# A change to a kernel

A Trainium2 kernel in raw Bass. Each change is traced through the code before it is run; then its result is given, and at the end why.

## The kernel

This version passes the check below. Parts that the changes do not touch are left out, as marked.

~~~python
from contextlib import ExitStack
import concourse.bass as bass
from concourse import mybir
F32 = mybir.dt.float32
F32R = mybir.dt.float32r
ALU = mybir.AluOpType
ACT = mybir.ActivationFunctionType
AX_X = mybir.AxisListType.X
P = 128
BANK = 512
FIRST = 4
EPS = 1e-5
class SbufMap:
    def __init__(self, nc, offset):
        self.nc, self.at = nc, offset
    def tensor(self, name, shape, dtype=F32):
        size = 4
        for n in shape[1:]:
            size *= n
        got = self.nc.alloc_sbuf_tensor_at(name, shape, dtype, offset=self.at)
        self.at += (size + 31) // 32 * 32
        assert self.at <= self.nc.sbuf_usable_end, name
        return got
def as_f32(tile):
    return tile.bitcast(F32)
def interleave(big, small, lead, rate):
# ... lines 27 to 29 left out
    while big or small:
        order += small[:rate]
        del small[:rate]
# ... lines 33 to 59 stand in the diff
    for b in range(4):
        under = SbufMap(nc, place.at)
# ... lines 62 to 64 left out
    q_hi, q_lo, k_hi, k_lo = ([place.tensor(f"{name}0", [P, L], F32R)] for name in ("q_hi", "q_lo", "k_hi", "k_lo"))
    for name, tiles in (("q_hi", q_hi), ("q_lo", q_lo), ("k_hi", k_hi), ("k_lo", k_lo)):
# ... lines 67 to 70 left out
    q32 = place.tensor("q32", [P, L])
    v_raw = place.tensor("v_raw", [P, JB, P])
    assert place.at == shared["nt_at"] + 8 * L * 4
# ... lines 74 to 83 stand in the diff
    first_rstd = [place.tensor(f"first_rstd{k}", [P, 1]) for k in range(FIRST)]
    first_neg_mean = [place.tensor(f"first_neg_mean{k}", [P, 1]) for k in range(FIRST)]
    first_shift = [place.tensor(f"first_shift{k}", [P, 1]) for k in range(FIRST)]
    gamma_col = place.tensor("gamma_col", [P, 1])
    stats = [place.tensor(f"stats{b}", [P, 12]) for b in range(2)]
    mean_var = [place.tensor(f"mean_var{b}", [P, 2]) for b in range(2)]
# ... lines 90 to 99 left out
    scores, attended = shared["scores"], shared["attended"]
# ... lines 101 to 107 stand in the diff
    s_negmean = sem("s_negmean")
    s_q32, s_qhi, s_qlo = sem("s_q32"), sem("s_qhi"), sem("s_qlo")
# ... lines 110 to 112 left out
    s_pthi, s_ptlo = sem("s_pthi"), sem("s_ptlo")
# ... lines 114 to 122 stand in the diff
    s_f_n = [sem(f"s_f_n{k}") for k in range(FIRST)]
    s_turn, s_hi, s_lo = shared["s_turn"], shared["s_hi"], shared["s_lo"]
    first_n = shared["first_n"]
# ... lines 126 to 128 left out
    def quarter_in(h, n, j, parity, lag):
        back = (j - lag) // JB
        at = (j - lag) % JB
        if isinstance(h, int) and h + back < 0 or isinstance(h, int) and h + back >= heads:
            return None
# ... lines 134 to 142 stand in the diff
        slot(heads - 1, (heads - 1) * JB, 1, False, True)
        return heads, heads * JB
    def sync(sp):
        def rows_of(h):
            return bass.ts(h, P)
        def load_x(h):
            sp.dma_start(x_raw[:], x[rows_of(h), :]).then_inc(s_x_in, 16)
        def load_k(h):
            sp.dma_start(k_raw[:], ctx[rows_of(h), :]).then_inc(s_k_in, 16)
# ... lines 152 to 154 left out
        def load_v_native(h, parity):
# ... lines 156 to 163 stand in the diff
            for pair in range(2):
# ... lines 165 to 168 left out
        def send_gain(h, half):
            sp.wait_ge(s_gain, h * 2 + half + 1)
            sp.dma_start(scratch[bass.ds(h * 2 + half, 1), :].rearrange("a (p j) -> (a p) j", p=P),
# ... lines 172 to 186 stand in the diff
            known = isinstance(h, int)
            if not first:
                gather(h - 1, n - JB, 1, 1 - parity)
# ... lines 190 to 205 stand in the diff
        load_v(0)
        for tile, dram in shared["loads"]:
            sp.dma_start(tile, dram).then_inc(s_pre, 16)
# ... lines 209 to 212 left out
        load_v_native(0, 0)
# ... lines 214 to 239 stand in the diff
            nc.gpsimd.tensor_tensor(q_scale[b][:], var_scaled[b][:], minus_half[:], ALU.pow).then_inc(s_qscale, 1)
            pool.wait_ge(s_negmean, h + 1)
            pool.wait_ge(s_qscale, h + 1)
            nc.gpsimd.tensor_tensor(q_shift[b][:], neg_mean[b][:], q_scale[b][:], ALU.mult).then_inc(s_qshift, 1)
        def low_keys(h, b):
            pool.wait_ge(s_khi, h + 1)
            nc.gpsimd.tensor_tensor(k_lo[b][:], k_raw[:], as_f32(k_hi[b][:]), ALU.subtract).then_inc(s_klo, 1)
# ... lines 247 to 255 stand in the diff
            count, half, q, _, parity = quarter
            keys = slice(*QUARTER_KEYS[q])
            pool.wait_ge(s_pthi, count + 1)
            nc.gpsimd.tensor_tensor(pt_lo[2 * parity + half][:, :, keys, :], pt[2 * parity + half][:, :, keys, :],
# ... lines 260 to 270 stand in the diff
            pool.wait_ge(s_f_rstd, k + 1)
# ... lines 272 to 290 stand in the diff
                    first_factor(0)
        nc.gpsimd.memset(minus_half[:], -0.5).then_inc(s_const, 1)
        nc.gpsimd.memset(shared["zero_col"][:], 0.0).then_inc(s_const, 1)
        nc.gpsimd.memset(ident[:], 0.0).then_inc(s_const, 1)
        pool.wait_ge(s_const, 3)
        nc.gpsimd.affine_select(out=ident[:], in_=ident[:], compare_op=ALU.not_equal, fill=1.0, base=0,
                                pattern=[[-1, P]], channel_multiplier=1).then_inc(s_const, 1)
# ... lines 298 to 300 left out
        for j in range(JB):
# ... lines 302 to 319 stand in the diff
        def high_probs(quarter):
            if quarter is None:
                return
            count, half, q, head, parity = quarter
            if q == 0:
                act.wait_ge(s_gather[half], head * GATHERS + GATHERS)
            if not (isinstance(head, int) and head < 1):
                act.wait_ge(s_pv, count - (JB - 1))
            nc.scalar.activation(hi[half][q][:], pt[2 * parity + half][:, :, slice(*QUARTER_KEYS[q]), :],
                                 ACT.Copy).then_inc(s_pthi, 1)
        def load_x(h):
            act.dma_start(x_raw[:], x[rows_of(h), :]).then_inc(s_x_in, 16)
        def load_k(h):
            act.dma_start(k_raw[:], ctx[rows_of(h), :]).then_inc(s_k_in, 16)
        def load_v(h):
            act.dma_start(v_raw[:, 0:SPLIT, :], ctx_t[rows_of(h), 0:SPLIT * P].rearrange("p (b d) -> p b d", d=P)
                         ).then_inc(s_v_in, 16)
# ... lines 337 to 345 stand in the diff
                act.wait_ge(s_blocks, s - 1)
            nc.scalar.activation(probs[j % 2][:], scores[j % 2][:], ACT.Exp, bias=neg_max[:, j:j + 1],
                                 accum_out=row_sum[b][:, j:j + 1]).then_inc(s_exp, 1)
        def queries(h, b):
            act.wait_ge(s_qshift, h + 1)
            if not (isinstance(h, int) and h == 0):
                act.wait_ge(s_qlo, h)
# ... lines 353 to 383 left out
        def slot(h, n, parity, first, last):
            known = isinstance(h, int)
            more = not (known and h + 2 >= heads)
            for j in range(JB):
# ... lines 388 to 403 left out
                if j == 5 and more:
                    act.wait_ge(s_q32, h + 2)
                    load_x(h + 2)
                if j == 5 and not first:
# ... lines 408 to 421 stand in the diff
                if last and j == 7:
# ... lines 423 to 427 left out
        def first_high(u):
            act.wait_ge(s_turn, u + 1)
            nc.scalar.activation(shared["nt_hi"][first_place(u)], first_turned[u % 2], ACT.Copy).then_inc(s_hi, 1)
        for j in range(4):
            high_probs(quarter_in(h, n, j, 0, HIGH_LAG))
            if j == 1:
                normalise_first(1)
# ... lines 435 to 446 stand in the diff
            if not (isinstance(s, int) and s < 2):
                pe.wait_ge(s_exp, s - 1)
            queries = slice(j * P, (j + 1) * P)
            for i, (q, k) in enumerate(((q_hi, k_hi), (q_hi, k_lo), (q_lo, k_hi))):
                if j == 0 and i == 0:
                    pe.wait_ge(s_qhi, h + 1)
# ... lines 453 to 457 left out
                for c in range(2):
                    last = mm(scores[j % 2][:, c * BANK:(c + 1) * BANK], q[b][:, queries],
                              k[b][:, c * BANK:(c + 1) * BANK], start=(i == 0), stop=(i == 2))
            last.then_inc(s_scores, 1)
        def attended_products(quarter):
# ... lines 463 to 465 left out
            at = 2 * b + half
            pe.wait_ge(s_ptlo, count + 1)
            if q == 0:
                if half == 0:
# ... lines 470 to 476 stand in the diff
                    v = v_lo if i == 2 else v_hi
                    moved = pt_lo[at][:, :, key, :] if i == 1 else hi[half][q][:, :, key - first_key, :]
# ... lines 479 to 482 left out
            ins.then_inc(s_pv, 1)
# ... lines 484 to 496 left out
        pe.wait_ge(s_const, 4)
        h, n = over_heads(pe, slot)
        for j in range(JB):
            attended_products(quarter_in(h, n, j, 0, LAG))
# ... lines 501 to 515 stand in the diff
            nc.vector.tensor_reduce(neg_max[:, j:j + 1], scores[j % 2][:], AX_X, ALU.max,
# ... lines 517 to 523 left out
        def statistics(h, b, c):
            if c == 0:
                dve.wait_ge(s_x_in, h * 16 + 16)
            nc.vector.bn_stats(stats[b][:, 6 * c:6 * c + 6],
                               x_raw[:, c * BANK:(c + 1) * BANK]).then_inc(s_stat, 1)
        def variance(h, b):
            nc.vector.bn_aggr(mean_var[b][:], stats[b][:]).then_inc(s_stats, 1)
            dve.wait_ge(s_stats, h + 1)
            nc.vector.tensor_scalar(neg_mean[b][:], mean_var[b][:, 0:1], -1.0, None, ALU.mult).then_inc(s_negmean, 1)
            nc.vector.tensor_scalar(var_scaled[b][:], mean_var[b][:, 1:2], EPS, float(P),
                                    ALU.add, ALU.mult).then_inc(s_var, 1)
        def inverse_sums(h, half, b):
# ... lines 536 to 541 stand in the diff
                nc.vector.bn_stats(stats[k % 2][:, 6 * c:6 * c + 6],
                                   first_n[k][:, c * BANK:(c + 1) * BANK]).then_inc(s_f_stat, 1)
            dve.wait_ge(s_f_stat, 2 * k + 2)
            nc.vector.bn_aggr(first_mean_var[k][:], stats[k % 2][:]).then_inc(s_f_stats, 1)
            dve.wait_ge(s_f_stats, k + 1)
            nc.vector.tensor_scalar(first_neg_mean[k][:], first_mean_var[k][:, 0:1], -1.0, None,
                                    ALU.mult).then_inc(s_f_var, 1)
            nc.vector.tensor_scalar(first_var_eps[k][:], first_mean_var[k][:, 1:2], EPS, None,
                                    ALU.add).then_inc(s_f_var, 1)
        def low_first(u):
            dve.wait_ge(s_hi, u + 1)
            at = first_place(u)
# ... lines 554 to 560 stand in the diff
                    dve.wait_ge(s_stat, h * 2 + 4)
                if j == 0 and not first:
# ... lines 563 to 570 stand in the diff
                    inverse_sums(h, 0, parity)
                if j in (0, 1) and not last:
# ... lines 573 to 603 stand in the diff
    groups = tiles // GT
    KB = D // P
    E = shared["w2_raw"].shape[2]
# ... lines 607 to 612 left out
    w2_both = shared["w2_both"]
    w2_raw, b1_col, b2_row = shared["w2_raw"], shared["b1_col"], shared["b2_row"]
    place = SbufMap(nc, shared["end"])
    home = shared["first_n"]
# ... lines 617 to 622 left out
    low, after = SbufMap(nc, place.at), SbufMap(nc, place.at)
    hidden = [place.tensor(f"hidden{b}", [P, BANK]) for b in range(2)]
# ... lines 625 to 637 stand in the diff
    logit_part = place.tensor("logit_part", [P, GT, E])
    logits = place.tensor("logits", [P, GT, E])
# ... lines 640 to 645 left out
    assert place.at <= shared["top_at"]
    work, lt_ps, l_ps, y_ps = (shared[name] for name in ("work", "lt_ps", "l_ps", "y_ps"))
# ... lines 648 to 654 stand in the diff
    s_squares, s_nhi, s_nlo = sem("s_squares"), sem("s_nhi"), sem("s_nlo")
# ... lines 656 to 665 left out
    s_y, s_yadd = [sem(f"s_y{b}") for b in range(2)], sem("s_yadd")
# ... lines 667 to 674 left out
    def gathered(k):
# ... lines 676 to 684 stand in the diff
    v_ready = len(chunks)
    chunks += [(u_raw[:, k, :], u_hi[:, k, :], u_lo[:, k, :]) for k in range(RB)]
    def chunks_at(e):
        return range(2 * e + 1, min(2 * e + 3, len(chunks)))
    def weights_loaded(eng, n):
        if n == 0:
            eng.wait_ge(shared["s_w1_low"], 16 * len(shared["w1_low_loads"]))
        if n in shared["w1_high_firsts"]:
            eng.wait_ge(shared["s_w1_high"][shared["w1_high_firsts"].index(n)], 16)
        if n == KB:
            eng.wait_ge(shared["s_v_all"], 16 * len(shared["v_loads"]))
        if n == v_ready:
# ... lines 697 to 703 stand in the diff
                sp.wait_ge(s_out[b], g * 32 + (i // 4) * 16)
            sp.dma_start(result[b][:], x1[bass.ts(g * GT + i // 2, P), i % 2 * BANK:(i % 2 + 1) * BANK]
                         ).then_inc(s_res[b], 16)
# ... lines 707 to 718 left out
        def spread_alpha(g, r):
# ... lines 720 to 723 left out
            for e in range(2):
                sp.dma_start(alpha_wide[r % 2][64 * e:64 * e + 64, :],
                             alphas[bass.ds(g * E + (2 * r + e), 1), :].rearrange("a n -> (a n)")
# ... lines 727 to 746 stand in the diff
            for r in range(RB):
                spread_alpha(g, r)
            store(g, 0)
            for i in range(1, 5):
                if not last and i < 3:
                    gather(g, i + 1)
                store(g, i)
# ... lines 754 to 760 stand in the diff
            sp.wait_ge(s_out[b], groups * 32)
    def gpsimd(pool):
# ... lines 763 to 788 stand in the diff
                                 bias=b1_col[:, e:e + 1]).then_inc(s_relu, 1)
            act.wait_ge(s_relu, g * KB + (e + 1))
            nc.scalar.activation(ht_hi[e % 2][:], hidden[e % 2][:], ACT.Copy).then_inc(s_hhi, 1)
        def high_gated(g, r):
            act.wait_ge(s_gated, g * RB + (r + 1))
            nc.scalar.activation(gt_hi[:, r, :], gated[:, r, :], ACT.Copy).then_inc(s_ghi, 1)
        def high_n(g, k):
            if k == 0:
                act.wait_ge(s_v, g * RB + RB)
            act.wait_ge(s_n_in[k], g * GATHERS + GATHERS)
            nc.scalar.activation(tokens_of(nt_hi, k), gathered(k), ACT.Copy).then_inc(s_nhi, 1)
        def slot(g, first, last):
# ... lines 801 to 807 stand in the diff
            act.wait_ge(s_centred, g + 1)
            nc.scalar.activation(e_logits[:], centred[:], ACT.Exp).then_inc(s_exp, 1)
            act.wait_ge(s_at_turn, g + 1)
            nc.scalar.activation(alpha_t[:], lt_ps[0:GT * E, 0:P], ACT.Copy).then_inc(s_at, 1)
            for r in range(RB):
                high_gated(g, r)
# ... lines 814 to 823 stand in the diff
        def hidden_products(g, e):
            def product(k, i):
                if k == 0 and i == 0:
                    if e == 0 and isinstance(g, int) and g == 0:
                        pe.wait_ge(s_lo, LEAD)
# ... lines 829 to 919 left out
    def low_weights(n, dve):
        raw, hi, lo = chunks[n]
        dve.wait_ge(s_whi, n + 1)
        nc.vector.tensor_tensor(lo, raw, as_f32(hi), ALU.subtract).then_inc(s_wlo, 1)
    def vector_first(dve):
        dve.wait_ge(s_w2, 1)
        nc.vector.tensor_tensor(w2_both[:, :, E:2 * E], w2_raw[:], as_f32(w2_both[:, :, 0:E]),
                                ALU.subtract).then_inc(s_w2, 1)
# ... lines 928 to 943 stand in the diff
        def turn_squares(g, k, first):
# ... lines 945 to 949 left out
            nc.vector.transpose(away[k][:].rearrange("p (m c) -> p m c", c=32), home[k][:]).then_inc(s_squares, 1)
# ... lines 951 to 980 left out
        def add_residual(g, i):
            dve.wait_ge(s_y[i % 2], g * GT + (i // 2 + 1))
            dve.wait_ge(s_res[i % 4], g * 32 + (i // 4 * 16 + 16))
            nc.vector.tensor_tensor(result[i % 4][:], y_ps[i % 2], result[i % 4][:],
                                    ALU.add).then_inc(s_yadd, 1)
        def slot(g, first, last):
            for e in range(KB):
# ... lines 988 to 990 left out
                if e in STATISTICS_AT and not last:
                    k = STATISTICS_AT.index(e)
                    statistics(g, k)
                    dve.wait_ge(s_stat, g * (2 * GT) + (2 * k + 2))
                if e in NORMALISED_AT and not last:
                    normalise(g, NORMALISED_AT.index(e))
                if e in SQUARES_AT and not last:
                    turn_squares(g, SQUARES_AT.index(e), first)
                low_hidden(g, e)
# ... lines 1000 to 1005 stand in the diff
            low_gated(g, 1)
# ... lines 1007 to 1009 left out
            for i in range(2 * GT):
                add_residual(g, i)
# ... lines 1012 to 1022 stand in the diff
    place = SbufMap(nc, (nc.sbuf_base + 31) // 32 * 32)
    shared = {
        "w2_raw": place.tensor("w2_raw", [P, KB, E]),
        "w2_both": place.tensor("w2_both", [P, KB, 2 * E], F32R),
        "b1_col": place.tensor("b1_col", [P, KB]),
        "b2_row": place.tensor("b2_row", [P, E]),
        "ident": place.tensor("ident", [P, P]),
# ... lines 1030 to 1045 left out
    shared["first_n"] = [place.tensor(f"first_n{k}", [P, D]) for k in range(FIRST)]
# ... lines 1047 to 1063 left out
    with ExitStack() as stack:
        def sem(name):
# ... lines 1066 to 1074 stand in the diff
        attended = shared["attended"] = [psum(f"attended{b}", [P, BANK]) for b in range(2)]
        halves = [slice(c * BANK, (c + 1) * BANK) for c in range(2)]
        shared["turned"] = [tile[:] for tile in spare]
        shared["spare"] = [tile[:].rearrange("p k n -> p (k n)") for tile in spare]
        shared["work"] = [scores[1][:, half] for half in halves]
# ... lines 1080 to 1110 stand in the diff
    from concourse.bass_utils import run_bass_kernel_spmd
    x = np.asarray(inputs["x"])
    ctx = np.asarray(inputs["ctx_2048"])
    B, S, D = x.shape
    heads = B * S // P
    U, V = np.asarray(inputs["L0_ffn_U"]), np.asarray(inputs["L0_ffn_V"])
    experts, _, rank = U.shape
    ctx_t = ctx.reshape(heads, P, 2, 2, D // P, P // 4).transpose(0, 5, 3, 2, 4, 1)
# ... lines 1119 to 1134 left out
    args = [nc.dram_tensor(name, a.shape, mybir.dt.from_np(a.dtype), kind="ExternalInput").ap()
            for name, a in arrays.items()]
    args.append(nc.dram_tensor("out", (B * S, D), F32, kind="ExternalOutput").ap())
# ... lines 1138 to 1140 left out
~~~

## The check

Each version is built for the chip and then run in the instruction-level simulator with its race detector on. The run must end, and the outputs must be finite and agree with the reference within bounds. A version can fail by a data race, a semaphore race, a deadlock, NaN or inf, wrong values, a read of memory that it has not written, or a refusal by the build. The simulator fills memory that was never written with NaN and refuses most reads of bytes that still belong to an earlier tile.

## Change 1, to the kernel above

~~~diff
--- before.py
+++ after.py
@@ -33,27 +33,26 @@
         order += big[:1]
         del big[:1]
     return order
-def attention(nc, sem, x, ctx, ctx_t, gamma, x1, scratch, shared):
+def attention(nc, sem, x, ctx, ctx_t, gamma, att, x1, scratch, shared):
     rows, L = x.shape
     heads = rows // P
     JB = L // P
     HALF = JB // 2
-    SPLIT = 5
+    SPLIT = 6
     NAT = JB - SPLIT
     QB = 4
     SB = P // QB
     LAG = 12
     LOW_LAG = 10
     HIGH_LAG = 9
-    QUARTER_KEYS = ((0, 1), (1, 2), (2, 3), (3, 5))
+    QUARTER_KEYS = ((0, 1), (1, 2), (2, 4), (4, 6))
     assert L == 2 * BANK and HALF * P == BANK
     place = SbufMap(nc, shared["loaded_at"])
     pb = [place.tensor(f"pb{b}", [P, QB * JB, HALF, SB]) for b in range(2)]
     hi = [[place.tensor(f"pt_hi{b}_{q}", [P, QB, hi_k - lo_k, P], F32R) for q, (lo_k, hi_k) in
            enumerate(QUARTER_KEYS)] for b in range(1)]
     top = SbufMap(nc, shared["top_at"])
-    x1_out = [top.tensor(f"x1_out{b}", [P, BANK]) for b in range(2)]
-    hi.append([(top if q < 2 else place).tensor(f"pt_hi1_{q}", [P, QB, hi_k - lo_k, P], F32R)
+    hi.append([(top if q < 3 else place).tensor(f"pt_hi1_{q}", [P, QB, hi_k - lo_k, P], F32R)
                for q, (lo_k, hi_k) in enumerate(QUARTER_KEYS)])
     assert place.at == shared["loaded_end"]
     pt, pt_lo = [], []
@@ -74,10 +73,10 @@
     v_hi = [place.tensor(f"v_hi{b}", [P, SPLIT, P], F32R) for b in range(2)]
     v_lo = [place.tensor(f"v_lo{b}", [P, SPLIT, P], F32R) for b in range(2)]
     v_nat = [place.tensor(f"v_nat{b}", [P, NAT, P]) for b in range(2)]
-    x_res = place.tensor("x_res", [P, L])
+    x_half = place.tensor("x_half", [P, BANK])
     probs = [place.tensor(f"probs{b}", [P, L]) for b in range(2)]
-    gain_row = [place.tensor(f"gain_row{b}", [P, BANK]) for b in range(2)]
-    scaled = [place.tensor(f"scaled{b}", [P, BANK]) for b in range(2)]
+    gain_row = place.tensor("gain_row", [P, BANK])
+    att_out = [place.tensor(f"att_out{b}", [P, BANK]) for b in range(2)]
     first_in_order = [place.tensor("first_in_order0", [P, L])] + shared["first_n"][:FIRST - 1]
     first_mean_var = [place.tensor(f"first_mean_var{k}", [P, 2]) for k in range(FIRST)]
     first_var_eps = [place.tensor(f"first_var_eps{k}", [P, 1]) for k in range(FIRST)]
@@ -101,7 +100,7 @@
     first_turned = shared["turned"]
     s_gamma = sem("s_gamma")
     s_x_in, s_k_in, s_v_in, s_vn_in = sem("s_x_in"), sem("s_k_in"), sem("s_v_in"), sem("s_vn_in")
-    s_res_in = [sem(f"s_res_in{b}") for b in range(2)]
+    s_res_in = sem("s_res_in")
     s_pre = shared["s_pre"]
     s_stat, s_stats, s_var, s_qscale, s_qshift = (sem("s_stat"), sem("s_stats"), sem("s_var"), sem("s_qscale"),
                                                   sem("s_qshift"))
@@ -114,9 +113,9 @@
     s_pv = shared["s_pv"]
     s_inv, s_gain = sem("s_inv"), sem("s_gain")
     s_gain_out = [sem(f"s_gain_out{b}") for b in range(2)]
-    s_gain_in = [sem(f"s_gain_in{b}") for b in range(2)]
-    s_scaled, s_added = sem("s_scaled"), shared["s_added"]
-    s_x1, s_const = shared["s_x1"], shared["s_const"]
+    s_gain_in, s_scaled, s_added = sem("s_gain_in"), sem("s_scaled"), sem("s_added")
+    s_att_out = shared["s_att_out"]
+    s_att, s_const = shared["s_att"], shared["s_const"]
     s_f_in = [sem(f"s_f_in{k}") for k in range(FIRST)]
     s_f_stat, s_f_stats, s_f_var, s_f_rstd = sem("s_f_stat"), sem("s_f_stats"), sem("s_f_var"), sem("s_f_rstd")
     s_f_shift = sem("s_f_shift")
@@ -134,9 +133,9 @@
         return n + (j - lag), at // 4, at % 4, h + back, (parity + back) % 2
     def over_heads(eng, slot):
         slot(0, 0, 0, True, False)
-        for h in range(1, 4):
+        for h in range(1, FIRST + 2):
             slot(h, h * JB, h % 2, False, False)
-        with eng.Fori(2, heads // 2 - 1) as pair:
+        with eng.Fori(FIRST // 2 + 1, heads // 2 - 1) as pair:
             slot(pair * 2, pair * (2 * JB), 0, False, False)
             slot(pair * 2 + 1, pair * (2 * JB) + JB, 1, False, False)
         slot(heads - 2, (heads - 2) * JB, 0, False, False)
@@ -156,8 +155,8 @@
             sp.dma_start(v_nat[parity][:], ctx_t[rows_of(h), SPLIT * P:].rearrange("p (b d) -> p b d", d=P)
                          ).then_inc(s_vn_in, 16)
         def load_residual(h, b):
-            half = slice(b * BANK, (b + 1) * BANK)
-            sp.dma_start(x_res[:, half], x[rows_of(h), half]).then_inc(s_res_in[b], 16)
+            sp.wait_ge(s_added, h * 2 + b)
+            sp.dma_start(x_half[:], x[rows_of(h), b * BANK:(b + 1) * BANK]).then_inc(s_res_in, 16)
         def gather(h, n, half, parity):
             sp.wait_ge(s_blocks, n + 4 * half + 4)
             dst = pt[2 * parity + half]
@@ -172,15 +171,21 @@
                           gain[half][:]).then_inc(s_gain_out[half], 16)
         def spread_gain(h, half):
             sp.wait_ge(s_gain_out[half], h * 16 + 16)
-            sp.dma_start(gain_row[half][:], scratch[bass.ds(h * 2 + half, 1), :].rearrange("a n -> (a n)")
-                          .partition_broadcast(P)).then_inc(s_gain_in[half], 16)
-        def store_x1(h, b):
-            sp.wait_ge(s_added, h * 2 + b + 1)
-            sp.dma_start(x1[rows_of(h), b * BANK:(b + 1) * BANK], x1_out[b][:]).then_inc(s_x1[b], 16)
+            sp.wait_ge(s_scaled, h * 2 + half)
+            sp.dma_start(gain_row[:], scratch[bass.ds(h * 2 + half, 1), :].rearrange("a n -> (a n)")
+                         .partition_broadcast(P)).then_inc(s_gain_in, 16)
+        def store_attended(h, b):
+            if isinstance(h, int) and h < FIRST:
+                sp.wait_ge(s_added, h * 2 + b + 1)
+                dst = x1
+            else:
+                sp.wait_ge(s_att_out, h * 2 + b + 1)
+                dst = att
+            sp.dma_start(dst[rows_of(h), b * BANK:(b + 1) * BANK], att_out[b][:]).then_inc(s_att[b], 16)
         def load_first(n):
             sp.wait_ge(s_scores, n)
             for b in range(2):
-                sp.wait_ge(s_x1[b], 16 * len(first_n))
+                sp.wait_ge(s_att[b], 16 * len(first_n))
             for k, tile in enumerate(first_n):
                 sp.dma_start(tile[:], x1[bass.ts(k, P), :]).then_inc(s_f_in[k], 16)
         def slot(h, n, parity, first, last):
@@ -190,16 +195,19 @@
             if last:
                 load_first(n)
             if not (known and h < 3):
-                store_x1(h - 3, 1)
+                store_attended(h - 3, 1)
+            if known and 2 <= h < FIRST + 2:
+                spread_gain(h - 2, 1)
+                load_residual(h - 2, 1)
             if not first:
                 send_gain(h - 1, 1)
-                spread_gain(h - 1, 0)
             gather(h, n, 0, parity)
             if not (known and h < 2):
-                store_x1(h - 2, 0)
+                store_attended(h - 2, 0)
             send_gain(h, 0)
-            if not first:
-                spread_gain(h - 1, 1)
+            if known and 1 <= h < FIRST + 1:
+                spread_gain(h - 1, 0)
+                load_residual(h - 1, 0)
         load_x(0)
         load_k(0)
         sp.dma_start(gamma_col[:], gamma.rearrange("a b -> (a b)").partition_broadcast(P)).then_inc(s_gamma, 16)
@@ -214,26 +222,20 @@
         h, n = over_heads(sp, slot)
         gather(h - 1, n - JB, 1, 1)
         send_gain(h - 1, 1)
-        spread_gain(h - 1, 0)
-        store_x1(h - 3, 1)
-        load_residual(h - 2, 1)
+        store_attended(h - 3, 1)
         sp.wait_ge(s_gather[0], heads * GATHERS)
         for tile, dram in shared["w1_low_loads"]:
             sp.dma_start(tile, dram).then_inc(shared["s_w1_low"], 16)
-        store_x1(h - 2, 0)
-        load_residual(h - 1, 0)
-        sp.wait_ge(s_scaled, h * 2 - 2)
-        spread_gain(h - 1, 1)
+        store_attended(h - 2, 0)
         sp.wait_ge(s_gather[1], heads * GATHERS)
         for k, (tile, dram) in enumerate(shared["w1_high_loads"]):
             sp.dma_start(tile, dram).then_inc(shared["s_w1_high"][k], 16)
-        store_x1(h - 2, 1)
-        load_residual(h - 1, 1)
-        store_x1(h - 1, 0)
+        store_attended(h - 2, 1)
+        store_attended(h - 1, 0)
         sp.wait_ge(s_pv, n)
         for tile, dram in shared["v_loads"]:
             sp.dma_start(tile, dram).then_inc(shared["s_v_all"], 16)
-        store_x1(h - 1, 1)
+        store_attended(h - 1, 1)
     def gpsimd(pool):
         def scale_of_queries(h, b):
             pool.wait_ge(s_var, h + 1)
@@ -247,9 +249,6 @@
         def low_values(h, b):
             pool.wait_ge(s_vhi, h + 1)
             nc.gpsimd.tensor_tensor(v_lo[b][:], v_raw[:, 0:SPLIT, :], as_f32(v_hi[b][:]), ALU.subtract).then_inc(s_vlo, 1)
-        def low_queries(h, b):
-            pool.wait_ge(s_qhi, h + 1)
-            nc.gpsimd.tensor_tensor(q_lo[b][:], q32[:], as_f32(q_hi[b][:]), ALU.subtract).then_inc(s_qlo, 1)
         def low_probs(quarter):
             if quarter is None:
                 return
@@ -260,11 +259,8 @@
                                     as_f32(hi[half][q][:]), ALU.subtract).then_inc(s_ptlo, 1)
         def add_residual(h, b):
             pool.wait_ge(s_scaled, h * 2 + b + 1)
-            pool.wait_ge(s_res_in[b], h * 16 + 16)
-            if not (isinstance(h, int) and h == 0):
-                pool.wait_ge(s_x1[b], h * 16)
-            nc.gpsimd.tensor_tensor(x1_out[b][:], x_res[:, b * BANK:(b + 1) * BANK], scaled[b][:],
-                                    ALU.add).then_inc(s_added, 1)
+            pool.wait_ge(s_res_in, (h * 2 + b) * 16 + 16)
+            nc.gpsimd.tensor_tensor(att_out[b][:], att_out[b][:], x_half[:], ALU.add).then_inc(s_added, 1)
         def first_factor(k):
             pool.wait_ge(s_f_var, 2 * k + 2)
             nc.gpsimd.tensor_tensor(first_rstd[k][:], first_var_eps[k][:], minus_half[:], ALU.pow).then_inc(s_f_rstd, 1)
@@ -272,19 +268,15 @@
             nc.gpsimd.tensor_tensor(first_shift[k][:], first_neg_mean[k][:], first_rstd[k][:],
                                     ALU.mult).then_inc(s_f_shift, 1)
         def slot(h, n, parity, first, last):
-            early = isinstance(h, int) and h < 2
+            own = isinstance(h, int) and 2 <= h < FIRST + 2
             for j in range(JB):
-                if j == 6 and not last:
-                    low_queries(h + 1, 1 - parity)
                 low_probs(quarter_in(h, n, j, parity, LOW_LAG))
-                if j == 0 and not (isinstance(h, int) and h < 3):
-                    add_residual(h - 3, 1)
                 if j == 2 and not last:
                     low_keys(h + 1, 1 - parity)
                 if j == 3 and not last:
                     scale_of_queries(h + 1, 1 - parity)
-                if j == 4 and not early:
-                    add_residual(h - 2, 0)
+                if j in (3, 7) and own:
+                    add_residual(h - 2, j // 4)
                 if j == 7:
                     low_values(h, parity)
                 if last and j == 6:
@@ -302,18 +294,17 @@
             if j == 0:
                 first_factor(1)
             low_probs(quarter_in(h, n, j, 0, LOW_LAG))
-            if j == 0:
-                add_residual(h - 3, 1)
-            if j == 1:
-                add_residual(h - 2, 0)
             if j in (1, 2):
                 first_factor(j + 1)
-            if j == 5:
-                add_residual(h - 2, 1)
         for j in range(2):
             low_probs(quarter_in(h + 1, n + JB, j, 1, LOW_LAG))
-        add_residual(h - 1, 0)
-        add_residual(h - 1, 1)
+    def take_attended(h, n, half, act):
+        act.wait_ge(s_pv, n + 4 * half + 4)
+        if not (isinstance(h, int) and h == 0):
+            act.wait_ge(s_att[half], h * 16)
+        nc.scalar.activation(att_out[half][:].rearrange("p (j a c) -> p a j c", j=HALF, c=SB),
+                             attended[half][:].rearrange("p (a j c) -> p a j c", j=HALF, c=SB),
+                             ACT.Copy).then_inc(s_att_out, 1)
     def scalar(act):
         def rows_of(h):
             return bass.ts(h, P)
@@ -337,9 +328,6 @@
         def load_v_native(h, parity):
             act.dma_start(v_nat[parity][:], ctx_t[rows_of(h), SPLIT * P:].rearrange("p (b d) -> p b d", d=P)
                          ).then_inc(s_vn_in, 16)
-        def load_residual(h, b):
-            half = slice(b * BANK, (b + 1) * BANK)
-            act.dma_start(x_res[:, half], x[rows_of(h), half]).then_inc(s_res_in[b], 16)
         def exps(s, j, b):
             act.wait_ge(s_max, s + 1)
             if not (isinstance(s, int) and s < 2):
@@ -408,14 +396,8 @@
                     if not (known and h < 2):
                         act.wait_ge(s_pv, n - JB)
                     load_v_native(h, parity)
-                if j == 6 and not first:
-                    if not (known and h < 2):
-                        act.wait_ge(s_added, h * 2 - 3)
-                    load_residual(h - 1, 0)
-                if j == 2 and not (known and h < 2):
-                    if not (known and h < 3):
-                        act.wait_ge(s_added, h * 2 - 4)
-                    load_residual(h - 2, 1)
+                if j in (1, 5) and not (known and h < 2):
+                    take_attended(h - 2, n - 2 * JB, j // 4, act)
                 if j == 4 and not last:
                     queries(h + 1, 1 - parity)
                     high_queries(h + 1, n + JB, 1 - parity)
@@ -435,12 +417,18 @@
             first_high(j)
             if j == 0:
                 gains(h - 1, 1)
+                take_attended(h - 2, n - 2 * JB, 0, act)
         normalise_first(2)
         normalise_first(3)
         for j in range(4, JB):
             high_probs(quarter_in(h, n, j, 0, HIGH_LAG))
             first_high(j)
+            if j == 5:
+                take_attended(h - 2, n - 2 * JB, 1, act)
         high_probs(quarter_in(h + 1, n + JB, 0, 1, HIGH_LAG))
+        take_attended(h - 1, n - JB, 0, act)
+    def scalar_end(act):
+        take_attended(heads - 1, (heads - 1) * JB, 1, act)
     def tensor(pe):
         mm = nc.tensor.matmul
         def score_products(s, j, h, b):
@@ -470,7 +458,7 @@
                     pe.wait_ge(s_vlo, h + 1)
                     pe.wait_ge(s_vn_in, h * 16 + 16)
                 if not (isinstance(h, int) and h == 0):
-                    pe.wait_ge(s_scaled, h * 2 + half - 1)
+                    pe.wait_ge(s_att_out, h * 2 + half - 1)
             first_key, end_key = QUARTER_KEYS[q]
             for key in range(first_key, end_key):
                 for i in range(3):
@@ -501,15 +489,6 @@
             turn_first(j)
         for j in range(4):
             attended_products(quarter_in(h + 1, n + JB, j, 1, LAG))
-    def scale_attended(h, n, half, dve):
-        dve.wait_ge(s_pv, n + 4 * half + 4)
-        dve.wait_ge(s_gain_in[half], h * 16 + 16)
-        if not (isinstance(h, int) and h == 0):
-            dve.wait_ge(s_added, h * 2 + half - 1)
-        nc.vector.tensor_tensor(scaled[half][:].rearrange("p (j a c) -> p a j c", j=HALF, c=SB),
-                                attended[half][:].rearrange("p (a j c) -> p a j c", j=HALF, c=SB),
-                                gain_row[half][:].rearrange("p (a c j) -> p a j c", j=HALF, c=SB),
-                                ALU.mult).then_inc(s_scaled, 1)
     def vector(dve):
         def maxima(s, j):
             dve.wait_ge(s_scores, s + 1)
@@ -536,6 +515,15 @@
             if not (isinstance(h, int) and h == 0):
                 dve.wait_ge(s_gain, h * 2 + half - 1)
             nc.vector.reciprocal(inv_sum[half][:], row_sum[b][:, half * HALF:(half + 1) * HALF]).then_inc(s_inv, 1)
+        def scale_attended(h, half):
+            dve.wait_ge(s_att_out, h * 2 + half + 1)
+            dve.wait_ge(s_gain_in, (h * 2 + half) * 16 + 16)
+            own = att_out[half][:].rearrange("p (j a c) -> p a j c", j=HALF, c=SB)
+            nc.vector.tensor_tensor(own, own, gain_row[:].rearrange("p (a c j) -> p a j c", j=HALF, c=SB),
+                                    ALU.mult).then_inc(s_scaled, 1)
+        def low_queries(h, b):
+            dve.wait_ge(s_qhi, h + 1)
+            nc.vector.tensor_tensor(q_lo[b][:], q32[:], as_f32(q_hi[b][:]), ALU.subtract).then_inc(s_qlo, 1)
         def first_statistics(k):
             dve.wait_ge(s_f_in[k], 16)
             for c in range(2):
@@ -554,7 +542,7 @@
             nc.vector.tensor_tensor(shared["nt_lo"][at], first_turned[u % 2], as_f32(shared["nt_hi"][at]),
                                     ALU.subtract).then_inc(s_lo, 1)
         def slot(h, n, parity, first, last):
-            early = isinstance(h, int) and h < 2
+            own = isinstance(h, int) and 2 <= h < FIRST + 2
             for j in range(JB):
                 maxima(n + j, j)
                 if j == 3 and not last:
@@ -563,8 +551,8 @@
                     blocks(n - 1, JB - 1, h - 1)
                 elif j > 0:
                     blocks(n + j - 1, j - 1, h)
-                if j in (2, 6) and not early:
-                    scale_attended(h - 2, n - 2 * JB, j // 4, dve)
+                if j in (3, 7) and own:
+                    scale_attended(h - 2, j // 4)
                 if j == 2 and not first:
                     inverse_sums(h - 1, 1, 1 - parity)
                 if j == 6:
@@ -573,31 +561,25 @@
                     statistics(h + 1, 1 - parity, j)
                 if j == 3 and not last:
                     variance(h + 1, 1 - parity)
+                if j == 6 and not last:
+                    low_queries(h + 1, 1 - parity)
                 if last and j in (5, 7):
                     first_statistics(j // 2 - 2)
         statistics(0, 0, 0)
         statistics(0, 0, 1)
         dve.wait_ge(s_stat, 2)
         variance(0, 0)
-        dve.wait_ge(s_qhi, 1)
-        nc.vector.tensor_tensor(q_lo[0][:], q32[:], as_f32(q_hi[0][:]), ALU.subtract).then_inc(s_qlo, 1)
+        low_queries(0, 0)
         h, n = over_heads(dve, slot)
         blocks(n - 1, JB - 1, h - 1)
-        scale_attended(h - 2, n - 2 * JB, 0, dve)
         inverse_sums(h - 1, 1, 1)
         first_statistics(2)
         first_statistics(3)
         dve.wait_ge(s_vlo, h)
-        for u in range(4):
+        for u in range(2 * FIRST):
             low_first(u)
-        scale_attended(h - 2, n - 2 * JB, 1, dve)
-        for u in range(4, 2 * FIRST):
-            low_first(u)
-        scale_attended(h - 1, n - JB, 0, dve)
-    def vector_end(dve):
-        scale_attended(heads - 1, (heads - 1) * JB, 1, dve)
-    return sync, gpsimd, scalar, tensor, vector, vector_end
-def mixture(nc, sem, x1, alphas, shared, out):
+    return sync, gpsimd, scalar, tensor, vector, scalar_end
+def mixture(nc, sem, x, att, x1, scratch, alphas, shared, out):
     rows, D = x1.shape
     tiles = rows // P
     GT = BANK // P
@@ -625,13 +607,17 @@
     ht_lo = [low.tensor(f"ht_lo{b}", [P, BANK], F32R) for b in range(2)]
     logits_t = after.tensor("logits_t", [2 * E, BANK])
     assert place.at == under.at
+    lent = SbufMap(nc, place.at)
     gt_hi = place.tensor("gt_hi", [P, RB, BANK], F32R)
+    gain_wide = lent.tensor("gain_wide", [P, D])
+    x_wide = [lent.tensor(f"x_wide{b}", [P, D]) for b in range(2)]
     alpha_wide = [place.tensor(f"alpha_wide{b}", [P, BANK]) for b in range(2)]
+    assert place.at == lent.at
     alpha_t = place.tensor("alpha_t", [GT * E, P])
     top = SbufMap(nc, shared["top_at"])
     result = [top.tensor(f"result{b}", [P, BANK]) for b in range(4)]
     ident, minus_half = shared["ident"], shared["minus_half"]
-    stats = place.tensor("stats2", [P, 12])
+    stats = [place.tensor(f"stats2{b}", [P, 12]) for b in range(2)]
     mean_var = [place.tensor(f"mean_var2{k}", [P, 2]) for k in range(GT)]
     var_eps = [place.tensor(f"var_eps{k}", [P, 1]) for k in range(GT)]
     rstd = [place.tensor(f"rstd{k}", [P, 1]) for k in range(GT)]
@@ -648,7 +634,8 @@
     value_ps = shared["spare"] + work
     s_u_in = sem("s_u_in")
     s_w2, s_whi, s_wlo = sem("s_w2"), sem("s_whi"), sem("s_wlo")
-    s_xin = [sem(f"s_xin{b}") for b in range(2)]
+    s_xin, s_gain_wide, s_mult, s_sum, s_x1 = sem("s_xin2"), sem("s_gain_wide"), sem("s_mult"), sem("s_sum"), sem("s_x1")
+    s_x_wide = [sem(f"s_x_wide{b}") for b in range(2)]
     s_stat, s_stats, s_var, s_rstd, s_normed = (sem("s_stat2"), sem("s_stats2"), sem("s_var2"),
                                                 sem("s_rstd"), sem("s_normed"))
     s_turn, s_lo = shared["s_turn"], shared["s_lo"]
@@ -676,9 +663,9 @@
         return home[k][:].rearrange("p (a k c) -> p a k c", a=4, c=32)
     def tokens_of(nt, k):
         return nt[:, :, k * P:(k + 1) * P].rearrange("p k (a c) -> p a k c", c=32)
-    STATISTICS_AT = (1, 2, 5, 6)
-    NORMALISED_AT = (2, 3, 6, 7)
-    SQUARES_AT = (3, 4)
+    STATISTICS_AT = (2, 3)
+    NORMALISED_AT = (3, 4)
+    SQUARES_AT = (4, 5)
     cols = [slice(e * P, (e + 1) * P) for e in range(KB)]
     chunks = [(w1_raw[:, :, c], w1_hi[:, :, c], w1_lo[:, :, c]) for c in cols]
     chunks += [(v_raw[:, k:k + 2, :], v_hi[:, k:k + 2, :], v_lo[:, k:k + 2, :]) for k in range(0, KB, 2)]
@@ -697,7 +684,19 @@
             eng.wait_ge(s_u_in, 16)
     def sync(sp):
         def load(t, k):
-            sp.dma_start(home[k][:], x1[bass.ts(t, P), :]).then_inc(s_xin[k % 2], 16)
+            sp.dma_start(home[k][:], att[bass.ts(t, P), :]).then_inc(s_xin, 16)
+        def load_gain(t, g, k):
+            if not (isinstance(g, int) and g == 0 and k == 0):
+                sp.wait_ge(s_mult, g * GT + k)
+            sp.dma_start(gain_wide[:], scratch[bass.ts(t, 2), :].rearrange("a n -> (a n)")
+                         .partition_broadcast(P)).then_inc(s_gain_wide, 16)
+        def load_x(t, g, k):
+            if k >= 2:
+                sp.wait_ge(s_sum, g * GT + (k - 1))
+            sp.dma_start(x_wide[k % 2][:], x[bass.ts(t, P), :]).then_inc(s_x_wide[k % 2], 16)
+        def store_x1(t, g, k):
+            sp.wait_ge(s_sum, g * GT + (k + 1))
+            sp.dma_start(x1[bass.ts(t, P), :], home[k][:]).then_inc(s_x1, 16)
         def load_residual(g, i):
             b = i % 4
             if not (isinstance(g, int) and g == 0 and i < 4):
@@ -727,20 +726,34 @@
                              .partition_broadcast(64)).then_inc(s_wide[r % 2], 16)
         def slot(g, first, last):
             if not last:
+                t = g * GT + GT
+                if not first:
+                    sp.wait_ge(s_y[1], g * GT)
+                load_gain(t, g, 0)
+                for k in range(2):
+                    load_x(t + k, g, k)
                 for k in range(2):
                     if first:
                         sp.wait_ge(s_turn, LEAD)
                     else:
                         sp.wait_ge(s_n_in[k + 2], g * GATHERS)
-                    load(g * GT + (GT + k), k)
+                    load(t + k, k)
                 if first:
-                    sp.wait_ge(shared["s_pv"], tiles * KB)
                     sp.dma_start(u_raw[:], shared["u_dram"]).then_inc(s_u_in, 16)
+                load_gain(t + 1, g, 1)
+                store_x1(t, g, 0)
+                load_x(t + 2, g, 2)
+                load_gain(t + 2, g, 2)
+                store_x1(t + 1, g, 1)
+                load_x(t + 3, g, 3)
                 gather(g, 0)
                 gather(g, 1)
                 for k in range(2, GT):
                     sp.wait_ge(s_n_in[k - 2], g * GATHERS + GATHERS)
-                    load(g * GT + (GT + k), k)
+                    load(t + k, k)
+                load_gain(t + 3, g, 3)
+                store_x1(t + 2, g, 2)
+                store_x1(t + 3, g, 3)
             for i in range(4):
                 load_residual(g, i)
             store_alpha(g)
@@ -754,7 +767,7 @@
                 load_residual(g, i + 3)
             for i in range(5, 2 * GT):
                 store(g, i)
-        for s in shared["s_x1"]:
+        for s in shared["s_att"]:
             sp.wait_ge(s, 16 * tiles)
         over_groups(sp, slot)
         for b in range(4):
@@ -763,26 +776,43 @@
         def factor(g, k):
             pool.wait_ge(s_var, g * GT + (k + 1))
             nc.gpsimd.tensor_tensor(rstd[k][:], var_eps[k][:], minus_half[:], ALU.pow).then_inc(s_rstd, 1)
+        def scale_and_add(g, k):
+            pool.wait_ge(s_xin, (g * GT + k) * 16 + 16)
+            pool.wait_ge(s_gain_wide, (g * GT + k) * 16 + 16)
+            halves = home[k][:].rearrange("p (h j q) -> p h j q", h=2, q=P)
+            nc.gpsimd.tensor_tensor(halves, halves, gain_wide[:].rearrange("p (h q j) -> p h j q", h=2, q=P),
+                                    ALU.mult).then_inc(s_mult, 1)
+            pool.wait_ge(s_x_wide[k % 2], g * 32 + (k // 2 * 16 + 16))
+            pool.wait_ge(s_mult, g * GT + (k + 1))
+            nc.gpsimd.tensor_tensor(home[k][:], home[k][:], x_wide[k % 2][:], ALU.add).then_inc(s_sum, 1)
         def low_n(g, k):
             pool.wait_ge(s_nhi, g * GT + (k + 1))
             nc.gpsimd.tensor_tensor(tokens_of(nt_lo, k), gathered(k), as_f32(tokens_of(nt_hi, k)),
                                     ALU.subtract).then_inc(s_nlo, 1)
         def slot(g, first, last):
             if not last:
-                for k in range(GT):
-                    factor(g, k)
+                for pair in range(2):
+                    for k in range(2 * pair, 2 * pair + 2):
+                        scale_and_add(g, k)
+                    for k in range(2 * pair, 2 * pair + 2):
+                        factor(g, k)
                 for k in range(GT):
                     low_n(g, k)
         over_groups(pool, slot)
+    def high_weights(n, act):
+        raw, hi, lo = chunks[n]
+        weights_loaded(act, n)
+        nc.scalar.activation(hi, raw, ACT.Copy).then_inc(s_whi, 1)
+    def scalar_first(act):
+        act.wait_ge(shared["s_pre"], 16 * len(shared["loads"]))
+        nc.scalar.activation(w2_both[:, :, 0:E], w2_raw[:], ACT.Copy).then_inc(s_w2, 1)
+        act.wait_ge(shared["s_pv"], KB * (tiles - 1))
+        high_weights(0, act)
     def scalar(act):
-        def split_weights(n):
-            raw, hi, lo = chunks[n]
-            weights_loaded(act, n)
-            nc.scalar.activation(hi, raw, ACT.Copy).then_inc(s_whi, 1)
         def high_hidden(g, e):
             act.wait_ge(s_hidden, g * KB + (e + 1))
             if isinstance(g, int) and g == 0 and e == 0:
-                act.wait_ge(shared["s_added"], 2 * tiles)
+                act.wait_ge(shared["s_att_out"], 2 * tiles)
             if not (isinstance(g, int) and g == 0 and e < 2):
                 act.wait_ge(s_route, g * KB + (e - 1))
             nc.scalar.activation(hidden[e % 2][:], work[e % 2], ACT.Relu,
@@ -801,7 +831,7 @@
             for e in range(KB):
                 if first:
                     for n in chunks_at(e):
-                        split_weights(n)
+                        high_weights(n, act)
                 high_hidden(g, e)
             act.wait_ge(s_route, g * KB + KB)
             nc.scalar.activation(logits_t[:], lt_ps[0:2 * E, :], ACT.Copy).then_inc(s_lt_out, 1)
@@ -814,10 +844,6 @@
             if not last:
                 for k in range(GT):
                     high_n(g, k)
-        act.wait_ge(shared["s_pre"], 16 * len(shared["loads"]))
-        nc.scalar.activation(w2_both[:, :, 0:E], w2_raw[:], ACT.Copy).then_inc(s_w2, 1)
-        act.wait_ge(shared["s_pv"], KB * (tiles - 1))
-        split_weights(0)
         over_groups(act, slot)
     def tensor(pe):
         mm = nc.tensor.matmul
@@ -928,16 +954,18 @@
         low_weights(0, dve)
     def vector(dve):
         def statistics(g, k):
-            b = k % 2
-            dve.wait_ge(s_xin[b], g * 32 + (k // 2 * 16 + 16))
+            dve.wait_ge(s_sum, g * GT + (k + 1))
             for c in range(2):
-                nc.vector.bn_stats(stats[:, 6 * c:6 * c + 6],
+                nc.vector.bn_stats(stats[k % 2][:, 6 * c:6 * c + 6],
                                    home[k][:, c * BANK:(c + 1) * BANK]).then_inc(s_stat, 1)
-        def variance(g, k):
-            nc.vector.bn_aggr(mean_var[k][:], stats[:]).then_inc(s_stats, 1)
+        def variance(g, k, others=None):
+            nc.vector.bn_aggr(mean_var[k][:], stats[k % 2][:]).then_inc(s_stats, 1)
             dve.wait_ge(s_stats, g * GT + (k + 1))
+            if others is not None:
+                dve.wait_ge(s_stat, others)
             nc.vector.tensor_scalar(var_eps[k][:], mean_var[k][:, 1:2], EPS, None, ALU.add).then_inc(s_var, 1)
         def normalise(g, k):
+            dve.wait_ge(s_x1, (g * GT + k) * 16 + 16)
             dve.wait_ge(s_rstd, g * GT + (k + 1))
             nc.vector.tensor_scalar(home[k][:], home[k][:], mean_var[k][:, 0:1], rstd[k][:],
                                     ALU.subtract, ALU.mult).then_inc(s_normed, 1)
@@ -1000,6 +1028,14 @@
                 if e in STATISTICS_AT and not last:
                     variance(g, k)
             softmax(g)
+            if not last:
+                statistics(g, 2)
+                dve.wait_ge(s_stat, g * (2 * GT) + 6)
+                statistics(g, 3)
+                variance(g, 2, g * (2 * GT) + 8)
+                variance(g, 3)
+                normalise(g, 2)
+                normalise(g, 3)
             gate(g, 0)
             gate(g, 1)
             low_gated(g, 0)
@@ -1012,11 +1048,12 @@
                 if i < 2 and not last:
                     turn_squares(g, i + 2, first)
         over_groups(dve, slot)
-    return sync, gpsimd, scalar, tensor, vector, vector_first
+    return sync, gpsimd, scalar, tensor, vector, scalar_first, vector_first
 def cross_attention_and_mixture(nc, x, ctx, ctx_t, gamma, u_t, v_t, w1, b1_t, w2, b2, out):
     D, KR = v_t.shape
     E = w2.shape[1]
     KB, RB = D // P, KR // P
+    att = nc.dram_tensor("attended_rows", tuple(x.shape), F32, kind="Internal").ap()
     x1 = nc.dram_tensor("x1", tuple(x.shape), F32, kind="Internal").ap()
     alphas = nc.dram_tensor("alphas", (x.shape[0] // BANK * E, BANK), F32, kind="Internal").ap()
     scratch = nc.dram_tensor("gains", (2 * x.shape[0] // P, BANK), F32, kind="Internal").ap()
@@ -1066,9 +1103,9 @@
             return stack.enter_context(nc.semaphore(name))
         def psum(name, shape):
             return stack.enter_context(nc.psum_tensor(name, shape, F32))
-        for name in ("s_pre", "s_const", "s_pv", "s_added", "s_turn", "s_hi", "s_lo", "s_w1_low", "s_v_all"):
+        for name in ("s_pre", "s_const", "s_pv", "s_att_out", "s_turn", "s_hi", "s_lo", "s_w1_low", "s_v_all"):
             shared[name] = sem(name)
-        shared["s_x1"] = [sem(f"s_x1{b}") for b in range(2)]
+        shared["s_att"] = [sem(f"s_att{b}") for b in range(2)]
         shared["s_w1_high"] = [sem(f"s_w1_high{k}") for k in range(len(shared["w1_high_loads"]))]
         scores = shared["scores"] = [psum(f"scores{b}", [P, 2 * BANK]) for b in range(2)]
         spare = [psum(f"spare{b}", [P, 4, P]) for b in range(2)]
@@ -1080,31 +1117,32 @@
         shared["lt_ps"] = scores[0][:, halves[0]]
         shared["l_ps"] = scores[0][:, halves[1]].rearrange("p (i n) -> p i n", n=P)
         shared["y_ps"] = [tile[:] for tile in attended]
-        parts = (attention(nc, sem, x, ctx, ctx_t, gamma, x1, scratch, shared), mixture(nc, sem, x1, alphas, shared, out))
+        *attention_parts, scalar_end = attention(nc, sem, x, ctx, ctx_t, gamma, att, x1, scratch, shared)
+        *mixture_parts, scalar_first, vector_first = mixture(nc, sem, x, att, x1, scratch, alphas, shared, out)
         block = stack.enter_context(nc.Block())
         @block.sync
         def _(sp):
-            for sync, *_ in parts:
-                sync(sp)
+            attention_parts[0](sp)
+            mixture_parts[0](sp)
         @block.gpsimd
         def _(pool):
-            for _, gpsimd, *_ in parts:
-                gpsimd(pool)
+            attention_parts[1](pool)
+            mixture_parts[1](pool)
         @block.scalar
         def _(act):
-            for _, _, scalar, *_ in parts:
-                scalar(act)
+            attention_parts[2](act)
+            scalar_first(act)
+            scalar_end(act)
+            mixture_parts[2](act)
         @block.tensor
         def _(pe):
-            for *_, tensor, _, _ in parts:
-                tensor(pe)
+            attention_parts[3](pe)
+            mixture_parts[3](pe)
         @block.vector
         def _(dve):
-            (*_, attention_vector, attention_end), (*_, mixture_vector, mixture_first) = parts
-            attention_vector(dve)
-            mixture_first(dve)
-            attention_end(dve)
-            mixture_vector(dve)
+            attention_parts[4](dve)
+            vector_first(dve)
+            mixture_parts[4](dve)
 def kernel(**inputs):
     import numpy as np
     import concourse.bacc as bacc
~~~

### Trace

1. Hunks in order.
- Attention head: SPLIT goes 5 to 6, QUARTER_KEYS change, `x1_out` goes, and three `hi[1]` tiles move to `top`.
- Buffers: `x_half`, one `gain_row` and `att_out[2]` replace `x_res`, `gain_row[2]` and `scaled[2]`.
- Semaphores: `s_res_in` and `s_gain_in` become single. `s_att_out` and `s_att[b]` are new, and `s_added` is now local.
- `over_heads`: Python slots 1..5, then `Fori(3, ...)`.
- Sync: `spread_gain` and `load_residual` run only for early heads. `store_attended` picks `x1` or `att`.
- gpsimd: `low_queries` leaves, and `add_residual` works in place on `att_out`.
- Scalar: `take_attended` empties PSUM. PE waits on `s_att_out`.
- Vector: `scale_attended` is in place and only for own heads. `low_queries` arrives.
- Mixture: `gain_wide` and `x_wide` share bytes with `gt_hi` and `alpha_wide`. `stats2` is doubled, `s_xin` and `s_x1` are single, and `scale_and_add`, `store_x1`, `load_gain` and `load_x` are new.
- Assembly: DRAM tensor `att`, and a new order of the parts.

2. Space of the quarters. The `hi[0]` tiles grow from 5 to 6 keys, at 4*128*4 = 2048 bytes per key, so 2048 bytes more. For `hi[1]`, `place` held 1+2 = 3 keys and now holds 2, so 2048 less. The sum `place.at == shared["loaded_end"]` is unchanged. `top` held 4096 of `x1_out` plus 2 keys (4096), which is 8192. It now holds 1+1+2 = 4 keys, also 8192. Both agree.

3. Lent area. `lent` takes 3*4096 = 12288 bytes. `place` takes RB*2048 + 2*2048. `spread_alpha` puts two experts on each 128 rows. The assert needs RB = 4, and the input sizes are not printed, so this one stays unclosed by arithmetic. Nothing in the printed lines contradicts it.

4. PSUM reuse in attention. PE writes `attended[half]` for head h after `s_att_out >= h*2 + half - 1`. For h=1, half 0, that is 1, the take of (0,0). Half 1 gives 2, the take of (0,1). Correct. `take_attended` waits `s_pv >= n + 4*half + 4`, which is the end of that half. It reads PSUM on ScalarE and writes fp32 to SBUF, which is legal.

5. Early heads. Own slots are h = 2..5, for heads 0..3. In slot 2, Act takes (0,0) at j=1. DVE waits `s_att_out >= 1` and `s_gain_in >= 16`, and scales at j=3. Pool waits `s_scaled >= 1` and `s_res_in >= 16`, then adds. SP issued `spread_gain(0,0)` and `load_residual(0,0)` in slot 1. The pair for (0,1) in slot 2 waits `s_scaled >= 1` and `s_added >= 1`. Each single semaphore therefore has one DMA in flight. No cycle shows.

6. Which stores belong to heads 0..3? `store_attended(h - 2, 0)` runs in slot h, so (3,0) is stored in slot 5. `store_attended(h - 3, 1)` also runs in slot h, so (0,1) goes out in slot 3, (1,1) in slot 4, (2,1) in slot 5 and (3,1) in slot 6. Does slot 6 have a Python h? `for h in range(1, FIRST + 2)` ends at 5. `eng.Fori(FIRST // 2 + 1, ...)` starts at pair = 3, with `slot(pair * 2, ...)`. So slot 6 is the loop's first trip and h is a register expression.

7. Follow that call. In `store_attended(h - 3, 1)`, the test `isinstance(h, int) and h < FIRST` is false although the value is 3. The else branch runs: `sp.wait_ge(s_att_out, h * 2 + b + 1)` means `s_att_out >= 8`, and `dst = att`. That count is met when Act's take of (3,1) ends, at j=5 of slot 5. After it, DVE scales `att_out[1]` at j=7 of slot 5 and Pool adds `x_half` into it at j=7. The DMA no longer waits for `s_added >= 8`.

8. Could another wait order the Pool add before this DMA? SP in slot 5 waited only `s_added >= 7`, in `load_residual(3, 1)`. At the start of slot 6 it runs `gather(5, ..., 1, ...)`, which waits `s_blocks >= 48`. The last of those blocks is issued on DVE at j=0 of slot 6, behind DVE's scale of (3,1), so the scale may be covered. The Pool add is not: nothing on DVE waits for `s_added`. Pool work that the scores of head 6 need (`low_keys`, `scale_of_queries`) sits at j=2 and 3 of slot 5, before the add. `low_values(5)` follows the add, but PE needs it only for head 5's products, 12 steps behind that head's scores. The last low probabilities of head 3 are at j=1 of slot 5. Some lines of the gather and the slot are left out, but no printed wait reaches the add. The DMA's read of `att_out[1]` and Pool's in-place write are unordered.

9. Second consequence. The rows of head 3, columns 512..1023 of `x1`, get no store at all. `load_first` later issues `x1[bass.ts(k, P), :]` for k = 3, whose `s_att[1] >= 64` is satisfied by the misdirected store. That reads DRAM that was never written. This comes at the last slot, after slot 6.

10. Mixture input. `load(t + k, k)` for k = 0, 1 issues two DMAs back to back on one `s_xin`, and Pool waits `(g*GT + k)*16 + 16`, which is 16 for k=0. The Trainium skill's DMA page warns that engines of a later DMA can fill an earlier count, so this is a semaphore hazard. `s_x1` has it too: `store_x1` for k=1 can start while that for k=0 is in flight. Both come after attention.

11. Gains in DRAM. `load_gain` reads `scratch` and waits only for `s_mult`. The last head's `send_gain` rows formerly had the `s_gain_out` wait in `spread_gain`, and no printed line waits for that count. The same skill page says one queue does not order two DMAs. This may be a late, further race.

12. Lent bytes in later groups. `s_y[1] >= g*GT` precedes the loads, and `statistics(g, 3)` waits `s_sum >= g*GT + 4` before `gate`, so `gt_hi` is written after the last read. `spread_alpha` follows `store_x1(t + 3, g, 3)`. These hold.

13. Weighing. The earliest fault is in slot 6: the store of head 3's second half takes the `att` branch without the add's semaphore, against Pool's write of `att_out[1]`. The unwritten `x1` rows are certain but are met later. The shared `s_xin` and the gain rows come later still. The forecast is a data race, with an unwritten read as the nearest alternative.

Verdict before the run: it fails with a data race (chance of passing: 4 in 100).

### Result

The version failed with a data race.

~~~text
RaceCondition: Single-core race (core 0)
READ(att_out1_112) without proper synchronization with prior op WRITE(att_out1_112) which is Pool instruction #81, but this READ is only synchronized with Pool instructions through #78. The current op is SDMA packets on HWDGE queue of SP (qSPDynamicHW) engines 0,1,2,3,4,5,6,7,8,9,10,11,12,13,14,15 (#140 on engine 0).
Prior Instruction I-1203 :  PL TensorTensor wait:S[s_res_in]>=128 out=[dt.float32@att_out1_112_set:[[512, 128], [1, 512]]] in=[dt.float32@att_out1_112_set:[[512, 128], [1, 512]], dt.float32@x_half_107_set:[[512, 128], [1, 512]]] op=AluOpType.add  update:S[s_added]++1
Current Instruction I-419 :  SP DMACopy out=[dt.float32@attended_rows_set:R[SP_tmp_417][[1024, 128], [1, 512]], R64[SP_bcreg1_lo:SP_bcreg1_hi]] in=[dt.float32@att_out1_112_set:[[512, 128], [1, 512]], R64[SP_bcreg1_lo:SP_bcreg1_hi]] queue=qSPDynamicHW mode=Copy oob_is_err=True cce_op=AluOpType.bypass single_packet=False ant_dge_precooked=True  update:S[s_att1]+=16
~~~

## Trying a fix

Steps 6 to 8 found it. I-1203 waits `s_res_in` >= 128, which is (3*2+1)*16+16, so Pool #81 adds head 3, half 1. I-419 is the loop's store to `attended_rows`, ordered only through #78. Step 10 names slips mended alongside, and a wait for step 11's gain rows is added too.

~~~diff
--- before.py
+++ after.py
@@ -134,7 +134,7 @@
     def over_heads(eng, slot):
         slot(0, 0, 0, True, False)
-        for h in range(1, FIRST + 2):
+        for h in range(1, FIRST + 4):
             slot(h, h * JB, h % 2, False, False)
-        with eng.Fori(FIRST // 2 + 1, heads // 2 - 1) as pair:
+        with eng.Fori(FIRST // 2 + 2, heads // 2 - 1) as pair:
             slot(pair * 2, pair * (2 * JB), 0, False, False)
             slot(pair * 2 + 1, pair * (2 * JB) + JB, 1, False, False)
@@ -236,4 +236,6 @@
         for tile, dram in shared["v_loads"]:
             sp.dma_start(tile, dram).then_inc(shared["s_v_all"], 16)
+        for b in range(2):
+            sp.wait_ge(s_gain_out[b], heads * 16)
         store_attended(h - 1, 1)
     def gpsimd(pool):
@@ -635,5 +637,6 @@
     s_u_in = sem("s_u_in")
     s_w2, s_whi, s_wlo = sem("s_w2"), sem("s_whi"), sem("s_wlo")
-    s_xin, s_gain_wide, s_mult, s_sum, s_x1 = sem("s_xin2"), sem("s_gain_wide"), sem("s_mult"), sem("s_sum"), sem("s_x1")
+    s_gain_wide, s_mult, s_sum = sem("s_gain_wide"), sem("s_mult"), sem("s_sum")
+    s_xin, s_x1 = [sem(f"s_xin2{b}") for b in range(2)], [sem(f"s_x1{b}") for b in range(2)]
     s_x_wide = [sem(f"s_x_wide{b}") for b in range(2)]
     s_stat, s_stats, s_var, s_rstd, s_normed = (sem("s_stat2"), sem("s_stats2"), sem("s_var2"),
@@ -685,5 +688,5 @@
     def sync(sp):
         def load(t, k):
-            sp.dma_start(home[k][:], att[bass.ts(t, P), :]).then_inc(s_xin, 16)
+            sp.dma_start(home[k][:], att[bass.ts(t, P), :]).then_inc(s_xin[k % 2], 16)
         def load_gain(t, g, k):
             if not (isinstance(g, int) and g == 0 and k == 0):
@@ -697,5 +700,5 @@
         def store_x1(t, g, k):
             sp.wait_ge(s_sum, g * GT + (k + 1))
-            sp.dma_start(x1[bass.ts(t, P), :], home[k][:]).then_inc(s_x1, 16)
+            sp.dma_start(x1[bass.ts(t, P), :], home[k][:]).then_inc(s_x1[k % 2], 16)
         def load_residual(g, i):
             b = i % 4
@@ -778,5 +781,5 @@
             nc.gpsimd.tensor_tensor(rstd[k][:], var_eps[k][:], minus_half[:], ALU.pow).then_inc(s_rstd, 1)
         def scale_and_add(g, k):
-            pool.wait_ge(s_xin, (g * GT + k) * 16 + 16)
+            pool.wait_ge(s_xin[k % 2], g * 32 + (k // 2 * 16 + 16))
             pool.wait_ge(s_gain_wide, (g * GT + k) * 16 + 16)
             halves = home[k][:].rearrange("p (h j q) -> p h j q", h=2, q=P)
@@ -966,5 +969,5 @@
             nc.vector.tensor_scalar(var_eps[k][:], mean_var[k][:, 1:2], EPS, None, ALU.add).then_inc(s_var, 1)
         def normalise(g, k):
-            dve.wait_ge(s_x1, (g * GT + k) * 16 + 16)
+            dve.wait_ge(s_x1[k % 2], g * 32 + (k // 2 * 16 + 16))
             dve.wait_ge(s_rstd, g * GT + (k + 1))
             nc.vector.tensor_scalar(home[k][:], home[k][:], mean_var[k][:, 0:1], rstd[k][:],
~~~

Slots 6 and 7 become Python slots, so head 3's second half waits `s_added` >= 8 and goes to `x1`; the loop starts at head 8. Parity semaphores separate the paired loads and stores, and SP waits for the last gain rows before the mixture. Two more semaphores and a shorter loop are small risks. Left-out lines and the bytes that `gain_wide` and `x_wide` borrow early from attention could still hide a fault, yet a pass is likelier than not. Chance of passing: 70 in 100.

The patched version passed the check.

The run confirms that unrolling through slot 7 cures the reported race: the change's split of `x1` and `att` stays. It was run in the simulator, not on a chip. The parity semaphores for `s_xin` and `s_x1` and the final `s_gain_out` waits were tested only together with it, so the run does not prove that each was needed. The price is two more Python slots, two more semaphores and SP's extra waits before the mixture.

## Why change 1 failed

The rule is that the index of this `Fori` loop is not a Python int, so a test by `isinstance` tells slots apart by how they were emitted, not by the head's value. It comes from the code of `over_heads`. Before the change `store_x1` made no such test: every store waited for `s_added` and went to `x1`, so no store's wait or target hung on where the unrolled slots end.

A chip would be harmed: nothing orders the DMA's read after the add. Even with lucky timing, that half of head 3 never reaches `x1`, from which `load_first` reads it.

The trace in hindsight. Steps 6 to 8 decided it, and their counts hold. Step 1 is false: "three `hi[1]` tiles move to `top`". Two were there already under `q < 2`, so one moves, as step 2's own counts show. Step 3's open assert held, since the version was built, which gives RB = 4. Step 9's unwritten rows were not reached by the failing run; the patched version stores them. Step 10's hazards follow from the printed lines, but that run stopped before them, and the patched version separates them without a run that shows them. Step 11's "a further race" is unproved: it rests partly on left-out lines, and the patched version adds the wait without testing the need for it.

To carry over. When a helper picks its wait or target by `isinstance(h, int)`, check every delayed call such as `h - 3` against the last unrolled slot: each special head's delayed uses must all fall in slots that pass a Python int.
